# A change to a kernel

A Trainium2 kernel in raw Bass. Each change is traced through the code before it is run; then its result is given, and at the end why.

## The inputs

From the reference program:

~~~python
kernel_name = 'mk_conv_preact_d2_conv_nchw768_32eb48'
~~~

The reference program's inputs, by name, type and shape:

~~~text
x: float32 [2, 768, 64, 64]
L0_conv_in_proj_w: float32 [1536, 768]
L0_conv_conv_w: float32 [1536, 1, 3, 3]
L0_conv_conv_b: float32 [1536]
L0_conv_x_proj_w: float32 [56, 1536]
L0_conv_dt_w: float32 [1, 1536, 48]
L0_conv_dt_b: float32 [1, 1536]
L0_conv_A_log: float32 [1, 1536, 4]
L0_conv_D_param: float32 [1, 1536]
L0_conv_ln_g: float32 [1536]
L0_conv_ln_b: float32 [1536]
L0_conv_out_proj_w: float32 [768, 1536]
L1_conv_W_qkv: float32 [768, 768]
L1_conv_W_out: float32 [768, 768]
L1_conv_temp: float32 [12, 1]
~~~

## The kernel

This version passes the check below. Parts that the changes do not touch are left out, as marked.

~~~python
from contextlib import ExitStack
import concourse.bass as bass
from concourse import mybir
from concourse.alu_op_type import AluOpType as ALU
F32 = mybir.dt.float32
F32R = mybir.dt.float32r
ACT = mybir.ActivationFunctionType
AX = mybir.AxisListType
P = 128
EXPSET = "natural_log_exp_and_others"
SPSET = "softplus"
def wait(eng, sem, value):
    if value > 0:
        eng.wait_ge(sem, value)
# ... lines 15 to 32 left out
def group_norm_scale(vec, pe, act, nc, s, stats, nstat, tmp, psum, quad, eps, scale, bias):
    own, dev, mean_g, var_g = tmp[:, 0:2], tmp[:, 2:3], tmp[:, 3:4], tmp[:, 4:5]
    lg, half = tmp[:, 5:6], tmp[:, 6:7]
    v, p, a = s
    def vector_steps(v0, p0, a0):
        if stats is None:
            nc.vector.tensor_copy(dev, own[:, 0:1]).then_inc(v, 1)
        else:
            nc.vector.bn_aggr(own, stats.rearrange("p n s -> p (n s)")).then_inc(v, 1)
        vec.wait_ge(p, p0 + 1)
        nc.vector.tensor_copy(mean_g, psum[:, 0:1]).then_inc(v, 1)
        vec.wait_ge(v, v0 + 2)
        nc.vector.tensor_sub(dev, own[:, 0:1], mean_g).then_inc(v, 1)
        vec.wait_ge(v, v0 + 3)
        nc.vector.tensor_mul(dev, dev, dev).then_inc(v, 1)
        vec.wait_ge(v, v0 + 4)
        nc.vector.tensor_add(dev, dev, own[:, 1:2]).then_inc(v, 1)
        vec.wait_ge(p, p0 + 2)
        nc.vector.tensor_scalar(var_g, psum[:, 1:2], eps, None, ALU.add).then_inc(v, 1)
        vec.wait_ge(a, a0 + 2)
        nc.vector.tensor_mul(lg, half, half).then_inc(v, 1)
        vec.wait_ge(v, v0 + 7)
        nc.vector.tensor_mul(lg, lg, var_g).then_inc(v, 1)
        vec.wait_ge(v, v0 + 8)
        nc.vector.tensor_scalar(lg, lg, -0.5, 1.5, ALU.mult, ALU.add).then_inc(v, 1)
        vec.wait_ge(v, v0 + 9)
        nc.vector.tensor_mul(scale, lg, half).then_inc(v, 1)
        vec.wait_ge(v, v0 + 10)
        nc.vector.tensor_scalar(bias, mean_g, scale, -1.0, ALU.mult, ALU.mult).then_inc(v, 1)
    def tensor_steps(v0, p0, a0):
        pe.wait_ge(v, v0 + 1)
        nc.tensor.matmul(psum[:, 0:1], quad, own[:, 0:1], start=True, stop=True).then_inc(p, 1)
        pe.wait_ge(v, v0 + 5)
        nc.tensor.matmul(psum[:, 1:2], quad, dev, start=True, stop=True).then_inc(p, 1)
    def scalar_steps(v0, p0, a0):
        act.wait_ge(v, v0 + 6)
        nc.scalar.activation(lg, var_g, ACT.Ln).then_inc(a, 1)
        act.wait_ge(a, a0 + 1)
        nc.scalar.activation(half, lg, ACT.Exp, scale=-0.5).then_inc(a, 1)
    return vector_steps, tensor_steps, scalar_steps
GN_V, GN_P, GN_A = 11, 2, 2
def build(nc, x, win, wout, xpw, dtw, cw, cols, alog, wqkv, wo2, temp, quad_d, pick_d, sel_d, selb_d,
          ident_d, out):
    B, C, H, W = x.shape
    T = H * W
    ROWS = 8
    N = ROWS * W
    CPB = H // ROWS
    NCH = B * CPB
    XT = C // P
    K = win.shape[0]
    NT = NCH * K
    R = dtw.shape[0]
    NS = 4
    PW = W + 2
    XTR = x.rearrange("b (p t) h w -> b p t (h w)", t=XT)
    OUTR = out.rearrange("b (p t) h w -> b p t (h w)", t=XT)
    x1_d = nc.dram_tensor("x1_scratch", [B, P, XT, T], F32).ap()
    woc_d = nc.dram_tensor("wout_scratch", [XT, P, K, P], F32).ap()
    bc_d = nc.dram_tensor("bc_scratch", [NCH, 2 * NS, N], F32).ap()
    q_d = nc.dram_tensor("q_scratch", [B, XT, CPB, P, N], F32).ap()
    with ExitStack() as keep:
        def sbk(name, shape):
            return keep.enter_context(nc.sbuf_tensor(name, shape, F32))
        quad = sbk("quad", [P, P])
        gsc = sbk("gsc", [P, 2 * B])
        gbi = sbk("gbi", [P, 2 * B])
        stats1 = sbk("stats1", [P, CPB * XT, 6])
        sum1 = sbk("sum1", [P, B, CPB * XT])
        sq1 = sbk("sq1", [P, B, CPB * XT])
        gtmp = sbk("gtmp", [P, 12])
# ... lines 104 to 110 left out
def layer0(nc, g):
    (B, C, T, N, ROWS, W, CPB, NCH, XT, K, NT, R, NS, PW) = (
        g[n] for n in "B C T N ROWS W CPB NCH XT K NT R NS PW".split())
    XTR, x1_d, woc_d, bc_d = g["XTR"], g["x1_d"], g["woc_d"], g["bc_d"]
    quad, gsc, gbi, stats1, gtmp = g["quad"], g["gsc"], g["gbi"], g["stats1"], g["gtmp"]
    sum1, sq1 = g["sum1"], g["sq1"]
    DI = K * P
    with ExitStack() as ctx:
        def sb(name, shape):
            return ctx.enter_context(nc.sbuf_tensor(name, shape, F32))
        cwt = sb("conv_w", [P, K, 9])
        colt = sb("cols", [P, 5, K])
        At = sb("A", [P, K * NS])
        xpt = sb("xproj_w", [P, K, 64])
        dtt = sb("dt_w", [64 + R, DI // 2])
        bm = sb("b_m", [P, XT])
        pick = sb("pick", [P, 2])
        ident0 = sb("ident0", [P, P])
        rst = sb("token_rstd", [P, N // P])
        tst = sb("token_stats", [P, 4, N // P])
# ... lines 131 to 241 stand in the diff
        WV = sb("win_v", [P, NW * XT * P + NV * (ROWS + 2) * PW])
        WR = WV[:, 0:NW * XT * P].rearrange("p (s t q) -> p s t q", s=NW, t=XT)
        OR = sb("wout_ring", [P, NO, HALF, P])
# ... lines 245 to 252 stand in the diff
        DL = sb("delta", [P, ND, N])
        DU = sb("du", [P, N])
        SQ = sb("sq", [P, 2, N])
        LS = sb("ln_sums", [P, N])
        CT = sb("conv_part", [P, 2, N])
        RS = sb("ln_rstd", [P, N])
        XD = sb("x_dbl", [P, N])
        JK = ctx.enter_context(nc.sbuf_tensor("sq_out", [P, N], mybir.dt.bfloat16))
        ST = sb("state", [P, K, NS])
        def ps(name, shape):
            return ctx.enter_context(nc.psum_tensor(name, shape, F32))
        p_in, p_cv, p_ln, p_op = (ps("p_" + n, [P, N]) for n in "in cv ln op".split())
        p_dt, p_da = ps("p_dt", [P, 2, N]), ps("p_da", [P, 2, N])
        p_sq, p_y = (p_ln[0:32, :], p_ln[32:64, :]), (p_ln[64:96, :], p_ln[96:P, :])
        def sem(name):
            return ctx.enter_context(nc.semaphore(name))
        s_win = [sem(f"s_win{n}") for n in range(NW)]
        s_wor = [sem(f"s_wor{n}") for n in range(NO)]
        s_xin, s_bw, s_b, s_c = sem("s_xin"), sem("s_bw"), sem("s_b"), [sem("s_c0"), sem("s_c1")]
        s_gv, s_gp, s_ga, s_st = sem("s_gv1"), sem("s_gp1"), sem("s_ga1"), sem("s_st1")
        s_xs = [sem(f"s_xst{n}") for n in range(4)]
        s_xrl = [sem(f"s_xrl{n}") for n in range(NX)]
        s_xrs = [sem(f"s_xrs{n}") for n in range(NX)]
# ... lines 276 to 284 stand in the diff
        NSP = 4
        S_XP, S_LN, S_OP = (12, 13, 14), 31, 31
        S_OV = S_OP + 2
        CL = NCH - 1
# ... lines 289 to 294 stand in the diff
            i = S - lag
            return i if 0 <= i < NT else None
# ... lines 297 to 307 left out
        def half_at(S):
            c, e = divmod(S - S_OP, K)
# ... lines 310 to 312 left out
            return r if not odd and 0 <= r < XT * CL else None
        NPIECE = CPB * XT
# ... lines 315 to 327 stand in the diff
            k = c % CPB
            lo = 0 if c == 0 else (ROWS * k + 1) * W
            hi = T if k == CPB - 1 else (ROWS * (k + 1) + 1) * W
            return lo, hi
        def joint(c):
            return c % CPB == CPB - 1 and c < CL
        def joints(c):
            return max(c, 0) // CPB if not joint(c) else c // CPB + 1
# ... lines 336 to 351 left out
        def rows(ap):
            return ap.rearrange("p (r w) -> p r w", w=W)
        def load_x(eng, c):
            lo, hi = cols_of(c)
            wait(eng, s_inp, K * c)
            eng.dma_start(XN[:, :, 0:hi - lo], XTR[c // CPB, :, :, lo:hi]).then_inc(s_xin, 16)
            if joint(c):
                eng.dma_start(XN[:, :, N - W:N], XTR[c // CPB + 1, :, :, 0:W]).then_inc(s_xin, 16)
        with nc.Block() as block:
            @block.sync
            def _(sp):
                def load_win(i):
                    if i < NT:
                        wait(sp, s_inp, i - NW + 1)
                        sp.dma_start(WR[:, i % NW], g["win"][i % K]).then_inc(s_win[i % NW], 16)
                def load_wout(e):
                    if e < 2 * XT * CL + 4:
                        wait(sp, s_op, e - NO + 1)
                        m, h = divmod(e % (2 * XT), 2)
                        if e >= 2 * XT * CL:
# ... lines 372 to 388 stand in the diff
                    r = out_at(S, S_OV - 1)
                    if r is not None:
                        c, m = divmod(r, XT)
                        b, k = divmod(c, CPB)
                        if r >= NX:
                            sp.wait_ge(s_xrs[r % NX], 16 * (r // NX))
                            sp.wait_ge(s_bn, r - NX + 1)
                        sp.dma_start(XR[:, r % NX, :], XTR[b, :, m, k * N:(k + 1) * N])\
                          .then_inc(s_xrl[r % NX], 16)
                    r = out_at(S, S_OV + 2)
                    if r is not None:
                        c, m = divmod(r, XT)
                        b, k = divmod(c, CPB)
# ... lines 402 to 408 stand in the diff
                        sp.wait_ge(s_xd, c + 1)
                        sp.dma_start(bc_d[c], XD[R:R + 2 * NS, :]).then_inc(s_bw, 16)
                        sp.wait_ge(s_bw, 16 * (c + 1))
                        wait(sp, s_dbu, K * c)
                        sp.dma_start(BB[:].rearrange("p n t -> p (n t)"),
                                     bc_d[c, 0:NS].rearrange("n t -> (n t)").partition_broadcast(P))\
# ... lines 415 to 422 left out
                    if S == NT + 2:
# ... lines 424 to 426 left out
                        for m in range(4):
                            dst = WOA[:, m] if m < 2 else WOB[:, m - 2]
                            sp.dma_start(dst, woc_d[m]).then_inc(s_wol, 16)
                    if S == S_PAIR:
                        sp.wait_ge(s_op, 2 * XT * (CL - 1))
                        for m in range(XT):
                            sp.dma_start(last_x(m), XTR[B - 1, :, m, T - N:T]).then_inc(s_xll, 16)
                for e in range(SLOTS - S_OP + 1, 2 * XT * CL + 4):
                    load_wout(e)
                for r in range(XT * CL, XT * NCH):
                    sp.wait_ge(s_ov, r + 1)
# ... lines 438 to 444 stand in the diff
                    pe.wait_ge(s_xd, i // K + 1)
                    wait(pe, s_delta, i)
                    wait(pe, s_rstd, norms_before(S))
                    for h in range(2):
                        jj = (i % K) // 2
                        nc.tensor.matmul(p_dt[:, h, :], dtt[64 * h:64 * h + R, jj * P:(jj + 1) * P],
# ... lines 451 to 481 stand in the diff
                    pe.wait_ge(s_xe, c + 1)
                    nc.tensor.matmul(p_dt[:, 1, :], fold[:], XD[:], start=True, stop=True).then_inc(s_xf, 1)
                def out_proj(c, m, ks):
# ... lines 485 to 487 left out
                    if ks[0] == 0:
                        wait(pe, s_ov, r)
                    pe.wait_ge(s_wor[e % NO], 16 * (e // NO + 1))
                    for k in ks:
                        last = nc.tensor.matmul(p_op[:], OR[:, e % NO, k - h * HALF, :], ucol(c * K + k),
                                                start=(k == 0), stop=(k == K - 1))
                    if ks[-1] % HALF == HALF - 1:
# ... lines 495 to 501 stand in the diff
                            pe.wait_ge(s_tap, len(TAPS) * NT)
                        else:
                            pe.wait_ge(s_delta, NT)
                            pe.wait_ge(s_rstd, CL)
                    pe.wait_ge(s_y, K * CL + ks[-1] + 1)
                    for k in ks:
                        for m in ms:
                            w = WOA[:, m] if m < 2 else WOB[:, m - 2]
                            last = nc.tensor.matmul(last_bank(m), w[:, k, :], ucol(K * CL + k),
                                                    start=(k == 0), stop=(k == K - 1))
                            if k == K - 1:
                                last.then_inc(s_opl, 1)
                def last_out_proj(m):
                    for h in range(2):
                        e = 2 * XT * CL + 2 * (m - 4) + h
                        pe.wait_ge(s_wor[e % NO], 16 * (e // NO + 1))
                        for k in range(h * HALF, (h + 1) * HALF):
# ... lines 519 to 533 stand in the diff
                    within = new is not None and new >= K
                    inside = new is not None and to_fold is not None
# ... lines 536 to 589 left out
                    for q in range(3):
# ... lines 591 to 596 left out
                        for k in range(4 * q, 4 * q + 4):
                            h = k % 2
                            last = nc.tensor.matmul(p_dt[64 * h:64 * h + 64, 0, :], xpt[:, k, :], ucol(c * K + k),
# ... lines 600 to 608 left out
                pe.wait_ge(s_ov, XT * CL)
                last_out_proj(4)
                last_out_proj(5)
# ... lines 612 to 624 stand in the diff
                        nc.scalar.activation(o, o, ACT.Identity, bias=gbi[:, b + 1:b + 2], scale=gsc[:, b + 1:b + 2])\
                          .then_inc(s_xn, 1)
                def decay(i, n):
                    j = i % K
                    act.wait_ge(s_delta, i + 1)
                    wait(act, s_cm, NS * i + n - 1)
                    nc.scalar.activation(p_da[:, n % 2, :], DL[:, i % ND, :], ACT.Exp,
                                         scale=At[:, j * NS + n:j * NS + n + 1]).then_inc(s_da, 1)
                def keep_state(i, p):
                    act.wait_ge(s_cm, NS * i + 2 * p + 2)
                    nc.scalar.activation(ST[:, i % K, 2 * p:2 * p + 2], p_da[:, :, N - 1], ACT.Copy).then_inc(s_scp, 1)
                def product(i, n):
                    wait(act, s_conv, 2 * (i - 1) + n + 1)
                    nc.scalar.activation(rows(CT[:, n]), win_view(i, 2, 1 + n), ACT.Copy,
                                         scale=cwt[:, i % K, 7 + n:8 + n]).then_inc(s_ct, 1)
                def row_out(i):
# ... lines 641 to 647 stand in the diff
                        act.wait_ge(s_du, i - ND + 1)
                        act.wait_ge(s_da, NS * (i - ND + 1))
                    nc.scalar.activation(DL[:, i % ND, :], p_dt[:, i % 2, :], ACT.Softplus,
                                         bias=dtb[:, i % K:i % K + 1]).then_inc(s_delta, 1)
                def evacuate(i):
                    c, j = divmod(i, K)
                    k = c % CPB
                    wait(act, s_tap, len(TAPS) * (i - NV + 1))
                    wait(act, s_ct, 2 * (i - NV + 1))
                    if c > 0 and k == 0:
                        act.wait_ge(s_hout, houts(i - K))
                        nc.scalar.activation(VS[:, i % NV, 1, 1:1 + W], HA[:, j, 1], ACT.Copy).then_inc(s_hin, 1)
                    if k > 0:
                        act.wait_ge(s_hout, houts(i - K))
                        nc.scalar.activation(VS[:, i % NV, 0:2, 1:1 + W], HA[:, j], ACT.Copy)\
# ... lines 663 to 705 stand in the diff
                        norm1_shift()
                    if S == S_NORM1 + 4:
                        norm1_scale()
                    c = chunk_at(S, S_LN + 2)
                    if c is not None:
                        act.wait_ge(s_rsb, c + 1)
                        wait(act, s_oa, XT * c)
                        nc.scalar.activation(RS[:], norm_bank(c)[:, 1, :], ACT.Copy).then_inc(s_rstd, 1)
# ... lines 714 to 751 left out
                    if c is not None:
                        act.wait_ge(s_xf, c + 1)
                        nc.scalar.activation(XD[:], p_dt[:, 1, :], ACT.Copy).then_inc(s_xd, 1)
                    if S % K == 0 and S < NT:
                        load_norm(S // K)
                    c = chunk_at(S, S_LN + 1)
# ... lines 758 to 764 stand in the diff
                        nc.scalar.preload_act_table_set(SPSET)
                        softplus(pairs[0])
                        softplus(pairs[0] + 1)
                        nc.scalar.preload_act_table_set(EXPSET)
# ... lines 769 to 819 left out
                for r in range(XT * CL, XT * NCH):
                    act.wait_ge(s_ov, r + 1)
                    wait(act, s_bn, r)
                    n = (r % XT) * CPB + CPB - 1
                    nc.scalar.activation(JK[:], last_x(r % XT), ACT.Square, bias=gbi[:, B - 1:B],
# ... lines 825 to 832 stand in the diff
                        gi = G[:, y % NG]
                        pool.wait_ge(s_cm, NS * (y + 1))
                        nc.gpsimd.dma_start(gi[:, 0:2], gi[:, 2:4], accum_op=ALU.add).then_inc(s_ns1[y % NG], 16)
                    b = tile(S, L_CONV + 1)
                    if b is not None:
                        pool.wait_ge(s_ct, 2 * b + 1)
                        pool.wait_ge(s_tap, len(TAPS) * (b + 1))
                        nc.gpsimd.tensor_tensor(ucol(b), ucol(b), CT[:, 0], ALU.add).then_inc(s_conv, 1)
                        pool.wait_ge(s_ct, 2 * b + 2)
                        pool.wait_ge(s_conv, 2 * b + 1)
                        nc.gpsimd.tensor_tensor(ucol(b), ucol(b), CT[:, 1], ALU.add).then_inc(s_conv, 1)
                    if i is not None:
                        pool.wait_ge(s_delta, i + 1)
                        wait(pool, s_dbu, i)
                        nc.gpsimd.tensor_tensor(DU[:], DL[:, i % ND, :], ucol(i), ALU.mult).then_inc(s_du, 1)
                    if i is not None:
                        c = i // K
                        pool.wait_ge(s_du, i + 1)
                        wait(pool, s_y, i - NG + 1)
                        pool.wait_ge(s_b, 16 * (c + 1))
                        nc.gpsimd.tensor_tensor(G[:, i % NG], DU[:].unsqueeze(1).broadcast_to([P, NS, N]),
                                                BB[:], ALU.mult).then_inc(s_dbu, 1)
                    if y is not None:
                        pool.wait_ge(s_ns1[y % NG], 16 * (y // NG + 1))
                        nc.gpsimd.tensor_tensor(gi[:, 0], gi[:, 0], gi[:, 1], ALU.add).then_inc(s_ns2, 1)
                    if y is not None:
                        pool.wait_ge(s_ns2, y + 1)
                        pool.wait_ge(s_skip, y + 1)
                        nc.gpsimd.tensor_tensor(ucol(y), ucol(y), gi[:, 0], ALU.add).then_inc(s_y, 1)
                    i = tile(S, 0)
                    if i is not None:
                        k, j = (i // K) % CPB, i % K
                        if j < NV and k in (0, CPB - 1):
                            wait(pool, s_tap, len(TAPS) * (i - NV + 1))
                            wait(pool, s_ct, 2 * (i - NV + 1))
                            nc.gpsimd.memset(VS[:, i % NV, 0 if k == 0 else ROWS + 1, :], 0.0).then_inc(s_zero, 1)
            @block.vector
            def _(vec):
# ... lines 871 to 881 left out
                def times_c(i, n):
                    vec.wait_ge(s_scan, NS * i + n + 1)
                    vec.wait_ge(s_c[n // 2], 16 * (i // K + 1))
                    nc.vector.tensor_tensor(G[:, i % NG, n], p_da[:, n % 2, :], CB[:, n], ALU.mult).then_inc(s_cm, 1)
                def tap(i, q):
# ... lines 887 to 891 left out
                        vec.wait_ge(s_tap, len(TAPS) * i + q)
# ... lines 893 to 898 stand in the diff
                    nc.vector.scalar_tensor_tensor(rows(dst), win_view(i, dy, dx),
                                                   cwt[:, j, 3 * dy + dx:3 * dy + dx + 1],
                                                   rows(p_cv[:]), ALU.mult, ALU.add).then_inc(s_tap, 1)
                def scale_out(r):
                    vec.wait_ge(s_op, 2 * r + 2)
                    vec.wait_ge(s_rstd, r // XT + 1)
                    nc.vector.tensor_tensor(p_op[:], p_op[:], RS[:], ALU.mult).then_inc(s_oa, 1)
                def residual_add(r):
                    m = r % XT
                    vec.wait_ge(s_oa, r + 1)
                    vec.wait_ge(s_xrl[r % NX], 16 * (r // NX + 1))
                    bb, k = divmod(r // XT, CPB)
# ... lines 911 to 924 stand in the diff
                        scan(a, 1)
# ... lines 926 to 951 left out
                    if c is not None:
# ... lines 953 to 957 left out
                        nc.vector.tensor_scalar(tst[:, 3, :], tcol(c, 5), -0.5, 1.5, ALU.mult, ALU.add)\
                          .then_inc(s_nt, 1)
                        vec.wait_ge(s_nt, 4 * c + 3)
                        nc.vector.tensor_tensor(rst[:], tcol(c, 4), tst[:, 3, :], ALU.mult).then_inc(s_nt, 1)
                    if b is not None:
                        for n in range(3, len(TAPS)):
                            tap(b, n)
# ... lines 965 to 971 stand in the diff
                    nc.vector.tensor_tensor(last_bank(m), last_bank(m), RS[:], ALU.mult).then_inc(s_oa, 1)
                def add_last(r):
# ... lines 974 to 980 stand in the diff
                    scale_last(r)
                    add_last(r)
def layer1(nc, g):
    (B, C, T, N, CPB, XT) = (g[n] for n in "B C T N CPB XT".split())
    x1_d, q_d, OUTR = g["x1_d"], g["q_d"], g["OUTR"]
    quad, gsc, gbi, gtmp = g["quad"], g["gsc"], g["gbi"], g["gtmp"]
    sum1, sq1 = g["sum1"], g["sq1"]
    NH = 12
# ... lines 989 to 992 left out
    with ExitStack() as ctx:
        def sb(name, shape, dtype=F32):
            return ctx.enter_context(nc.sbuf_tensor(name, shape, dtype))
        WX = sb("w_split", [P, XT, XT, 2, P], F32R)
# ... lines 997 to 1000 left out
        RX = sb("x1_ring", [P, NRX, N])
        LT = sb("logits_t", [P, N])
# ... lines 1003 to 1017 left out
        WR = RX[:].rearrange("p s n -> p (s n)")[:, 0:2 * C].rearrange("p (s q o) -> p s q o", s=2, q=XT)
# ... lines 1019 to 1022 left out
        def sem(name):
            return ctx.enter_context(nc.semaphore(name))
# ... lines 1025 to 1654 left out
def kernel(**inputs):
# ... lines 1656 to 1659 left out
    C, DI = 768, 1536
    XT, K = C // P, DI // P
    NH = a["l1_temp"].shape[0]
# ... lines 1663 to 1665 left out
    pick = np.zeros((P, 2, P), np.float32)
# ... lines 1667 to 1694 left out
~~~

## The check

Each version is built for the chip and then run in the instruction-level simulator with its race detector on. The run must end, and the outputs must be finite and agree with the reference within bounds. A version can fail by a data race, a semaphore race, a deadlock, NaN or inf, wrong values, a read of memory that it has not written, or a refusal by the build. The simulator fills memory that was never written with NaN and refuses most reads of bytes that still belong to an earlier tile.

## Change 1, to the kernel above

~~~diff
--- before.py
+++ after.py
@@ -131,111 +131,8 @@
         fold = sb("fold", [P, P])
         ones32 = sb("ones32", [P, 32])
         convb, dtb, Dp, lng, lnb = (colt[:, n, :] for n in range(5))
-        with ExitStack() as c0:
-            NXR = 4
-            xs = c0.enter_context(nc.sbuf_tensor("xstage", [P, NXR, T], F32))
-            stats0 = c0.enter_context(nc.sbuf_tensor("stats0", [P, CPB * XT, 6], F32))
-            wst = c0.enter_context(nc.sbuf_tensor("wstage", [P, K, C], F32))
-            wsg = c0.enter_context(nc.sbuf_tensor("wscaled", [P, K, C], F32))
-            avg = c0.enter_context(nc.sbuf_tensor("avg", [P, P], F32))
-            swap = c0.enter_context(nc.sbuf_tensor("swap", [P, P], F32))
-            pm = c0.enter_context(nc.psum_tensor("pm", [P, 2, 512], F32))
-            pb = c0.enter_context(nc.psum_tensor("pb", [P, 512], F32))
-            pg = c0.enter_context(nc.psum_tensor("pg", [P, 512], F32))
-            s_par = c0.enter_context(nc.semaphore("s_par"))
-            s_wst = c0.enter_context(nc.semaphore("s_wst"))
-            s_xs = [c0.enter_context(nc.semaphore(f"s_xs{n}")) for n in range(NXR)]
-            s_st = c0.enter_context(nc.semaphore("s_st"))
-            s_gv = c0.enter_context(nc.semaphore("s_gv"))
-            s_gp = c0.enter_context(nc.semaphore("s_gp"))
-            s_ga = c0.enter_context(nc.semaphore("s_ga"))
-            s_set = c0.enter_context(nc.semaphore("s_set"))
-            s_wsg = c0.enter_context(nc.semaphore("s_wsg"))
-            s_cm = c0.enter_context(nc.semaphore("s_colmean"))
-            s_bmp = c0.enter_context(nc.semaphore("s_bmp"))
-            s_cen = c0.enter_context(nc.semaphore("s_cen"))
-            s_wod = c0.enter_context(nc.semaphore("s_wod"))
-            s_A = c0.enter_context(nc.semaphore("s_A"))
-            H2 = C // 2
-            dtw2 = g["dtw"].rearrange("r (j two p) -> two r j p", two=2, p=P)
-            params = [(cwt[:], g["cw"]), (colt[:], g["cols"]), (At[:], g["alog"]),
-                      (dtt[0:R, :].rearrange("r (j p) -> r j p", p=P), dtw2[0]),
-                      (dtt[64:64 + R, :].rearrange("r (j p) -> r j p", p=P), dtw2[1]),
-                      (quad[:], g["quad_d"]), (fold[:], g["ident_d"]), (ident0[:], g["ident_d"]),
-                      (swap[0:64, :], g["ident_d"][64:P, :]), (swap[64:P, :], g["ident_d"][0:64, :])]
-            NB = T // 512
-            with nc.Block() as block:
-                @block.sync
-                def _(sp):
-                    for dst, src in params:
-                        sp.dma_start(dst, src).then_inc(s_par, 16)
-                    sp.wait_ge(s_set, 4)
-                    sp.dma_start(xpt[:, :, 0:R + 2 * NS], g["xpw"]).then_inc(s_par, 16)
-                    sp.dma_start(wst[:], g["wout"]).then_inc(s_wst, 16)
-                    for t in range(XT):
-                        wait(sp, s_st, NB * (t - NXR + 1))
-                        sp.dma_start(xs[:, t % NXR, :], XTR[0, :, t, :]).then_inc(s_xs[t % NXR], 16)
-                    sp.wait_ge(s_cen, 2 * K)
-                    for m in range(XT):
-                        sp.dma_start(woc_d[m], wsg[:, :, m * P:(m + 1) * P]).then_inc(s_wod, 16)
-                    sp.wait_ge(s_wod, 16 * XT)
-                norm_vector, norm_tensor, norm_scalar = group_norm_scale(
-                    nc.vector, nc.tensor, nc.scalar, nc, (s_gv, s_gp, s_ga), stats0, NB * XT, gtmp, pg, quad[:],
-                    1e-5, gsc[:, 0:1], gbi[:, 0:1])
-                @block.vector
-                def _(vec):
-                    nc.vector.memset(avg[:], 1.0 / DI).then_inc(s_set, 1)
-                    nc.vector.memset(ones32[:], 1.0).then_inc(s_set, 1)
-                    nc.vector.memset(pick[0:64, 0:1], 0.0)
-                    nc.vector.memset(pick[0:64, 1:2], 1.0 / (32 * DI))
-                    nc.vector.memset(pick[64:P, 0:1], 1.0 / (32 * DI))
-                    nc.vector.memset(pick[64:P, 1:2], 0.0).then_inc(s_set, 1)
-                    nc.vector.memset(xpt[:], 0.0).then_inc(s_set, 1)
-                    for t in range(XT):
-                        if t == XT - 2:
-                            vec.wait_ge(s_cm, 2)
-                            vec.wait_ge(s_wsg, K)
-                            for k in range(K):
-                                for h in range(2):
-                                    o = wsg[:, k, h * H2:(h + 1) * H2]
-                                    nc.vector.tensor_sub(o, o, pm[:, h, 0:H2]).then_inc(s_cen, 1)
-                        vec.wait_ge(s_xs[t % NXR], 16 * (t // NXR + 1))
-                        for q in range(NB):
-                            nc.vector.bn_stats(stats0[:, t * NB + q, :],
-                                               xs[:, t % NXR, q * 512:(q + 1) * 512]).then_inc(s_st, 1)
-                    vec.wait_ge(s_par, 16 * (len(params) + 1))
-                    nc.vector.tensor_add(fold[:], fold[:], swap[:]).then_inc(s_set, 1)
-                    vec.wait_ge(s_st, NB * XT)
-                    norm_vector(0, 0, 0)
-                    vec.wait_ge(s_bmp, 1)
-                    nc.vector.tensor_copy(bm[:], pb[:, 0:XT]).then_inc(s_set, 1)
-                @block.scalar
-                def _(act):
-                    nc.scalar.preload_act_table_set(EXPSET)
-                    act.wait_ge(s_par, 16 * (len(params) + 1))
-                    nc.scalar.activation(At[:], At[:], ACT.Exp).then_inc(s_A, 1)
-                    act.wait_ge(s_A, 1)
-                    nc.scalar.mul(At[:], At[:], -1.0).then_inc(s_A, 1)
-                    act.wait_ge(s_wst, 16)
-                    for k in range(K):
-                        nc.scalar.activation(wsg[:, k, :], wst[:, k, :], ACT.Copy,
-                                             scale=lng[:, k:k + 1]).then_inc(s_wsg, 1)
-                    norm_scalar(0, 0, 0)
-                @block.tensor
-                def _(pe):
-                    pe.wait_ge(s_set, 1)
-                    pe.wait_ge(s_wsg, K)
-                    for h in range(2):
-                        for k in range(K):
-                            last = nc.tensor.matmul(pm[:, h, 0:H2], avg[:], wsg[:, k, h * H2:(h + 1) * H2],
-                                                    start=(k == 0), stop=(k == K - 1))
-                        last.then_inc(s_cm, 1)
-                    for m in range(XT):
-                        for k in range(K):
-                            last = nc.tensor.matmul(pb[:, m:m + 1], wst[:, k, m * P:(m + 1) * P],
-                                                    lnb[:, k:k + 1], start=(k == 0), stop=(k == K - 1))
-                    last.then_inc(s_bmp, 1)
-                    norm_tensor(0, 0, 0)
+        H2 = C // 2
+        NB = T // 512
         NW, NO, NV, NX, NG, ND = 2, 2, 3, 2, 3, 5
         NU = 3 * K + 4
         HALF = K // 2
@@ -245,8 +142,8 @@
         VS = WV[:, NW * XT * P:].rearrange("p (s r w) -> p s r w", s=NV, r=ROWS + 2)
         HA = sb("halo", [P, K, 2, W])
         UY = sb("uy", [P, NU, N])
-        BB = sb("B_bc", [P, NS, N])
-        CB = sb("C_bc", [P, NS, N])
+        BC = sb("bc", [P, 2 * NS, N])
+        BB, CB = BC[:, 0:NS, :], BC[:, NS:2 * NS, :]
         XN = sb("xn", [P, XT, N + W])
         XR = sb("x_res", [P, NX, N])
         G = sb("g_ring", [P, NG, NS, N])
@@ -276,9 +173,9 @@
         (s_xn, s_inp, s_row, s_rowev, s_vev, s_hin, s_hout, s_tap0, s_tap, s_silu, s_xp, s_xd, s_dt,
          s_delta, s_du, s_dbu, s_da, s_scan, s_scp, s_cm, s_skip,
          s_ns2, s_y, s_sq, s_ln, s_ls, s_rsb, s_e2, s_var, s_vare, s_lv, s_rs0, s_nt,
-         s_rstd, s_op, s_ov, s_bn, s_pad, s_zero, s_oa, s_xe, s_xf, s_ct, s_conv) = (sem("q_" + n) for n in (
+         s_rstd, s_op, s_ov, s_bn, s_zero, s_oa, s_xe, s_xf, s_ct, s_conv) = (sem("q_" + n) for n in (
              "xn inp row rowev vev hin hout tap0 tap silu xp xd dt delta du dbu da "
-             "scan scp cm skip ns2 y sq ln ls rsb e2 var vare lv rs0 nt rstd op ov bn pad "
+             "scan scp cm skip ns2 y sq ln ls rsb e2 var vare lv rs0 nt rstd op ov bn "
              "zero oa xe xf ct conv").split())
         s_ns1 = [sem(f"q_ns1_{n}") for n in range(NG)]
         L_CONV, S_SP, L_CH, L_SCAN, L_Y, L_SQ = 2, 15, 16, 17, 18, 19
@@ -289,6 +186,23 @@
         S_PAIR = K * CL + L_SQ
         SLOTS = K * CL + S_LN + 3
         s_wol, s_opl, s_xll, s_xsl = sem("q_wol"), sem("q_opl"), sem("q_xll"), sem("q_xsl")
+        s_set = sem("q_set")
+        WT = UY[:, 18:36, :].rearrange("p c n -> p (c n)").rearrange("p (k m) -> p k m", k=K)
+        WSTORE = woc_d.rearrange("m p k q -> p k m q")
+        XRAW = G[:].rearrange("p g s n -> p (g s) n")
+        swap, lngd = XD[:, 0:P], XD[:, P:P + K]
+        dtw2 = g["dtw"].rearrange("r (j two p) -> two r j p", two=2, p=P)
+        params = [(At[:], g["alog"]), (cwt[:], g["cw"]), (quad[:], g["quad_d"]), (fold[:], g["ident_d"]), (ident0[:], g["ident_d"]),
+                  (swap[0:64, :], g["ident_d"][64:P, :]), (swap[64:P, :], g["ident_d"][0:64, :]),
+                  (dtt[0:R, :].rearrange("r (j p) -> r j p", p=P), dtw2[0]),
+                  (dtt[64:64 + R, :].rearrange("r (j p) -> r j p", p=P), dtw2[1])]
+        PAR = 16 * (len(params) + 1)
+        WIN = 32
+        WST = WIN + 16 * K
+        SET_X, SET_C, SET_L, SET_F, SET_B = 1, 6, 7, 8, 9
+        S_CEN = 3
+        BM, PM = 1, 3
+        NX0 = XT - 1
         WOA = XN[:].rearrange("p t n -> p (t n)")[:, 0:2 * K * P].rearrange("p (m k q) -> p m k q", m=2, k=K)
         WOB = WV[:, 0:2 * K * P].rearrange("p (m k q) -> p m k q", m=2, k=K)
         def tile(S, lag):
@@ -315,13 +229,24 @@
         S_NORM1 = NPIECE // 2 + 1
         def stage(n):
             return UY[:, NU - 4 + n % 4, :]
+        def stage0(t):
+            return (UY[:, 0:8, :], UY[:, 8:16, :], XRAW[:, 0:8, :], BC[:])[t % 4]
+        def xs_count(n):
+            return n // 4 + 1 + (2 if n % 4 < XT - 4 else 1)
+        def bank_in(i):
+            return p_op if i < 2 * K and i % 2 else p_in
+        def same_bank(i):
+            return i - 2 if i <= 2 * K else i - 1
+        norm0_vector, norm0_tensor, norm0_scalar = group_norm_scale(
+            nc.vector, nc.tensor, nc.scalar, nc, (s_gv, s_gp, s_ga), stats1[:], CPB * XT, gtmp, p_op, quad[:],
+            1e-5, gsc[:, 0:1], gbi[:, 0:1])
         def houts(i):
             return max(min(i + 1, NT - K), 0)
         def hins(i):
             return max(i + 1 - K, 0)
         def zeros(i):
             b, r = divmod(i, CPB * K)
-            return 2 * NV * b + min(r + 1, NV) + min(max(r + 1 - (CPB - 1) * K, 0), NV)
+            return 1 + 2 * NV * b + min(r + 1, NV) + min(max(r + 1 - (CPB - 1) * K, 0), NV)
         def first_rows(i):
             return min(i + 1, K)
         def cols_of(c):
@@ -372,17 +297,36 @@
                             m += XT - 2
                         sp.dma_start(OR[:, e % NO], woc_d[m, :, h * HALF:(h + 1) * HALF, :])\
                           .then_inc(s_wor[e % NO], 16)
+                sp.dma_start(colt[:], g["cols"]).then_inc(s_wol, 16)
+                sp.dma_start(WT, g["wout"]).then_inc(s_wol, 16)
+                sp.dma_start(stage0(0).rearrange("p c n -> p (c n)"), XTR[0, :, 0, :]).then_inc(s_xs[0], 16)
+                for dst, src in params:
+                    sp.dma_start(dst, src).then_inc(s_xll, 16)
+                sp.wait_ge(s_set, SET_X)
+                sp.dma_start(xpt[:, :, 0:R + 2 * NS], g["xpw"]).then_inc(s_xll, 16)
+                for t in range(1, XT):
+                    wait(sp, s_st, NB * (t - 3))
+                    sp.dma_start(stage0(t).rearrange("p c n -> p (c n)"), XTR[0, :, t, :]).then_inc(s_xs[t % 4], 16)
+                load_x(sp, 0)
                 for i in range(NW - 1):
                     load_win(i)
-                load_wout(0)
+                lo, hi = cols_of(1)
+                sp.wait_ge(s_st, 3 * NB)
+                sp.dma_start(XRAW[:, 0:XT, 0:hi - lo], XTR[0, :, :, lo:hi]).then_inc(s_xsl, 16)
                 for S in range(SLOTS):
-                    if S == 0:
-                        load_x(sp, 0)
                     load_win(S + NW - 1)
+                    if 0 <= S - S_CEN - 1 < K:
+                        k = S - S_CEN - 1
+                        sp.wait_ge(s_set, SET_B + 2 * (k + 1))
+                        sp.dma_start(WSTORE[:, k], WT[:, k, :].rearrange("p (m q) -> p m q", q=P)).then_inc(s_wol, 16)
+                    if S == S_OP - 1:
+                        sp.wait_ge(s_wol, WST)
+                        load_wout(0)
                     for n in (2 * S, 2 * S + 1):
                         if n < NPIECE:
                             t, k = divmod(n, CPB)
-                            wait(sp, s_st, n - 3)
+                            if n > 3:
+                                sp.wait_ge(s_st, NPIECE + n - 3)
                             sp.dma_start(stage(n), XTR[1, :, t, k * N:(k + 1) * N]).then_inc(s_xs[n % 4], 16)
                     if S >= S_OP:
                         load_wout(S - S_OP + 1)
@@ -402,7 +346,7 @@
                         sp.wait_ge(s_ov, r + 1)
                         sp.dma_start(x1_d[b, :, m, k * N:(k + 1) * N], XR[:, r % NX, :])\
                           .then_inc(s_xrs[r % NX], 16)
-                    if S % K == K - 1 and S < NT - 1:
+                    if S % K == K - 1 and K <= S < NT - 1:
                         load_x(sp, (S + 1) // K)
                     c = chunk_at(S, S_XP[2] + 1)
                     if c is not None:
@@ -438,7 +382,7 @@
                     sp.dma_start(x1_d[B - 1, :, r % XT, T - N:T], last_x(r % XT)).then_inc(s_xsl, 16)
                 for n in range(NX):
                     sp.wait_ge(s_xrs[n], 16 * ((XT * CL - n + NX - 1) // NX))
-                sp.wait_ge(s_xsl, 16 * XT)
+                sp.wait_ge(s_xsl, 16 + 16 * XT)
             @block.tensor
             def _(pe):
                 def delta_pair(i, S):
@@ -451,31 +395,28 @@
                                          XD[64 * h:64 * h + R, :], start=True, stop=True).then_inc(s_dt, 1)
                 def first_row(i):
                     pe.wait_ge(s_win[i % NW], 16 * (i // NW + 1))
-                    pe.wait_ge(s_xn, 1)
-                    wait(pe, s_vev, i)
-                    wait(pe, s_hout, houts(i - 1))
+                    wait(pe, s_rowev, i)
                     for t in range(XT):
-                        last = nc.tensor.matmul(p_in[:, 0:W], WR[:, i % NW, t, :], XN[:, t, 0:W],
+                        if i == 0:
+                            pe.wait_ge(s_xn, t + 1)
+                        last = nc.tensor.matmul(p_ln[:, 0:W], WR[:, i % NW, t, :], XN[:, t, 0:W],
                                                 start=(t == 0), stop=(t == XT - 1))
                     last.then_inc(s_row, 1)
                 def in_proj(i, fold_of, pair_of, S):
                     c, j = divmod(i, K)
                     lo, hi = cols_of(c)
                     pe.wait_ge(s_win[i % NW], 16 * (i // NW + 1))
-                    pe.wait_ge(s_xn, c + 1 + joints(c))
-                    wait(pe, s_vev, i)
-                    wait(pe, s_hout, houts(i - 1))
-                    off = 0
-                    if c == 0:
-                        off = W
-                        pe.wait_ge(s_rowev, first_rows(i))
+                    pe.wait_ge(s_xn, NX0 + c + 1 + joints(c))
+                    wait(pe, s_vev, same_bank(i) + 1)
+                    wait(pe, s_hout, houts(same_bank(i)))
+                    off = W if c == 0 else 0
                     n = N if joint(c) else hi - lo - off
                     for t in range(XT):
                         if t == 1 and fold_of is not None:
                             fold_xproj(fold_of)
                         if t == 3 and pair_of is not None:
                             delta_pair(pair_of, S)
-                        last = nc.tensor.matmul(p_in[:, 0:n], WR[:, i % NW, t, :], XN[:, t, off:off + n],
+                        last = nc.tensor.matmul(bank_in(i)[:, 0:n], WR[:, i % NW, t, :], XN[:, t, off:off + n],
                                                 start=(t == 0), stop=(t == XT - 1))
                     last.then_inc(s_inp, 1)
                 def fold_xproj(c):
@@ -495,7 +436,7 @@
                         last.then_inc(s_op, 1)
                 def last_products(ms, ks):
                     if ks[0] == 0:
-                        pe.wait_ge(s_wol, 16 * 4)
+                        pe.wait_ge(s_wol, WST + 16 * 4)
                         if ms[0] == 0:
                             pe.wait_ge(s_vev, NT)
                             pe.wait_ge(s_hout, houts(NT - 1))
@@ -519,15 +460,30 @@
                             last = nc.tensor.matmul(last_bank(m), OR[:, e % NO, k - h * HALF, :], ucol(K * CL + k),
                                                     start=(k == 0), stop=(k == K - 1))
                         last.then_inc(s_op, 1)
+                pe.wait_ge(s_wol, WIN)
+                for m in range(XT):
+                    for k in range(K):
+                        last = nc.tensor.matmul(p_dt[:, 1, m:m + 1], WT[:, k, m * P:(m + 1) * P], lnb[:, k:k + 1],
+                                                start=(k == 0), stop=(k == K - 1))
+                last.then_inc(s_opl, 1)
+                pe.wait_ge(s_set, SET_L)
+                for h in range(2):
+                    for k in range(K):
+                        last = nc.tensor.matmul(p_da[:, h, 0:H2], lngd[:, k:k + 1].broadcast_to([P, P]),
+                                                WT[:, k, h * H2:(h + 1) * H2], start=(k == 0), stop=(k == K - 1))
+                    last.then_inc(s_opl, 1)
+                pe.wait_ge(s_xll, PAR)
+                norm0_tensor(0, 0, 0)
+                pe.wait_ge(s_set, SET_F)
                 for S in range(SLOTS):
                     if S == S_NORM1 + 1:
-                        pe.wait_ge(s_gv, 1)
+                        pe.wait_ge(s_gv, GN_V + 1)
                         nc.tensor.matmul(p_op[:, 0:1], quad[:], gtmp[:, 0:1], start=True, stop=True).then_inc(s_gp, 1)
                     if S == S_NORM1 + 3:
-                        pe.wait_ge(s_ga, 4)
+                        pe.wait_ge(s_ga, GN_A + 4)
                         nc.tensor.matmul(p_op[:, 1:2], quad[:], gtmp[:, 2:3], start=True, stop=True).then_inc(s_gp, 1)
                     if S == S_OP:
-                        pe.wait_ge(s_ga, 13)
+                        pe.wait_ge(s_ga, GN_A + 13)
                     pairs = pairs_at(S)
                     new = tile(S, 0)
                     to_fold = chunk_at(S, S_XP[2] + 1)
@@ -612,13 +568,31 @@
             @block.scalar
             def _(act):
                 nc.scalar.preload_act_table_set(EXPSET)
-                act.wait_ge(s_pad, 1)
+                act.wait_ge(s_zero, 1)
+                act.wait_ge(s_wol, WIN)
+                act.wait_ge(s_xll, PAR)
+                nc.scalar.activation(At[:], At[:], ACT.Exp).then_inc(s_lv, 1)
+                act.wait_ge(s_lv, 1)
+                nc.scalar.mul(At[:], At[:], -1.0).then_inc(s_lv, 1)
+                act.wait_ge(s_lv, 2)
+                norm0_scalar(0, 0, 0)
+                act.wait_ge(s_gv, GN_V)
                 def load_norm(c):
                     lo, hi = cols_of(c)
-                    act.wait_ge(s_xin, 16 * (c + 1 + joints(c)))
                     b = c // CPB
                     o = XN[:, :, 0:hi - lo]
-                    nc.scalar.activation(o, o, ACT.Identity, bias=gbi[:, b:b + 1], scale=gsc[:, b:b + 1])\
+                    if c == 0:
+                        act.wait_ge(s_xin, 16)
+                        for t in range(XT):
+                            nc.scalar.activation(o[:, t], o[:, t], ACT.Identity, bias=gbi[:, 0:1], scale=gsc[:, 0:1])\
+                              .then_inc(s_xn, 1)
+                        return
+                    if c == 1:
+                        act.wait_ge(s_xsl, 16)
+                        act.wait_ge(s_inp, K)
+                    else:
+                        act.wait_ge(s_xin, 16 * (c + joints(c)))
+                    nc.scalar.activation(o, XRAW[:, 0:XT, 0:hi - lo] if c == 1 else o, ACT.Identity, bias=gbi[:, b:b + 1], scale=gsc[:, b:b + 1])\
                       .then_inc(s_xn, 1)
                     if joint(c):
                         o = XN[:, :, N - W:N]
@@ -641,7 +615,7 @@
                     wait(act, s_tap, len(TAPS) * (i - NV + 1))
                     wait(act, s_ct, 2 * (i - NV + 1))
                     act.wait_ge(s_row, first_rows(i))
-                    nc.scalar.activation(VS[:, i % NV, 1, 1:1 + W], p_in[:, 0:W], ACT.Copy).then_inc(s_rowev, 1)
+                    nc.scalar.activation(VS[:, i % NV, 1, 1:1 + W], p_ln[:, 0:W], ACT.Copy).then_inc(s_rowev, 1)
                 def softplus(i):
                     act.wait_ge(s_dt, i + 1)
                     if i >= ND:
@@ -663,43 +637,43 @@
                           .then_inc(s_hin, 1)
                     act.wait_ge(s_inp, i + 1)
                     nr = ROWS - 1 if k == CPB - 1 else ROWS
-                    nc.scalar.activation(VS[:, i % NV, 2:2 + nr, 1:1 + W], rows(p_in[:, 0:nr * W]), ACT.Copy)\
+                    nc.scalar.activation(VS[:, i % NV, 2:2 + nr, 1:1 + W], rows(bank_in(i)[:, 0:nr * W]), ACT.Copy)\
                       .then_inc(s_vev, 1)
                     if k < CPB - 1:
                         wait(act, s_hin, hins(i))
-                        nc.scalar.activation(HA[:, j], rows(p_in[:, N - 2 * W:N]), ACT.Copy).then_inc(s_hout, 1)
+                        nc.scalar.activation(HA[:, j], rows(bank_in(i)[:, N - 2 * W:N]), ACT.Copy).then_inc(s_hout, 1)
                     elif c < CL:
                         wait(act, s_hin, hins(i))
-                        nc.scalar.activation(HA[:, j, 1], p_in[:, N - W:N], ACT.Copy).then_inc(s_hout, 1)
+                        nc.scalar.activation(HA[:, j, 1], bank_in(i)[:, N - W:N], ACT.Copy).then_inc(s_hout, 1)
                 def norm1_shift():
                     own_m, own_v, dev, mean = gtmp[:, 0:1], gtmp[:, 1:2], gtmp[:, 2:3], gtmp[:, 3:4]
-                    act.wait_ge(s_gp, 1)
+                    act.wait_ge(s_gp, GN_P + 1)
                     nc.scalar.activation(mean, p_op[:, 0:1], ACT.Copy).then_inc(s_ga, 1)
                     nc.scalar.activation(dev, p_op[:, 0:1], ACT.Identity, bias=own_m, scale=-1.0).then_inc(s_ga, 1)
-                    act.wait_ge(s_ga, 2)
+                    act.wait_ge(s_ga, GN_A + 2)
                     nc.scalar.activation(gtmp[:, 7:8], dev, ACT.Square).then_inc(s_ga, 1)
-                    act.wait_ge(s_ga, 3)
+                    act.wait_ge(s_ga, GN_A + 3)
                     nc.scalar.activation(dev, gtmp[:, 7:8], ACT.Identity, bias=own_v).then_inc(s_ga, 1)
                 def norm1_scale():
                     mean, var, lg, half, t = (gtmp[:, n:n + 1] for n in range(3, 8))
                     scale, bias = gsc[:, 1:2], gbi[:, 1:2]
-                    act.wait_ge(s_gp, 2)
+                    act.wait_ge(s_gp, GN_P + 2)
                     nc.scalar.activation(var, p_op[:, 1:2], ACT.Copy, bias=1e-5).then_inc(s_ga, 1)
-                    act.wait_ge(s_ga, 5)
+                    act.wait_ge(s_ga, GN_A + 5)
                     nc.scalar.activation(lg, var, ACT.Ln).then_inc(s_ga, 1)
-                    act.wait_ge(s_ga, 6)
+                    act.wait_ge(s_ga, GN_A + 6)
                     nc.scalar.activation(half, lg, ACT.Exp, scale=-0.5).then_inc(s_ga, 1)
-                    act.wait_ge(s_ga, 7)
+                    act.wait_ge(s_ga, GN_A + 7)
                     nc.scalar.activation(t, half, ACT.Square).then_inc(s_ga, 1)
-                    act.wait_ge(s_ga, 8)
+                    act.wait_ge(s_ga, GN_A + 8)
                     nc.scalar.activation(lg, t, ACT.Copy, scale=var).then_inc(s_ga, 1)
-                    act.wait_ge(s_ga, 9)
+                    act.wait_ge(s_ga, GN_A + 9)
                     nc.scalar.activation(t, lg, ACT.Copy, bias=1.5, scale=-0.5).then_inc(s_ga, 1)
-                    act.wait_ge(s_ga, 10)
+                    act.wait_ge(s_ga, GN_A + 10)
                     nc.scalar.activation(scale, t, ACT.Copy, scale=half).then_inc(s_ga, 1)
-                    act.wait_ge(s_ga, 11)
+                    act.wait_ge(s_ga, GN_A + 11)
                     nc.scalar.activation(t, mean, ACT.Copy, scale=scale).then_inc(s_ga, 1)
-                    act.wait_ge(s_ga, 12)
+                    act.wait_ge(s_ga, GN_A + 12)
                     nc.scalar.activation(bias, t, ACT.Copy, scale=-1.0).then_inc(s_ga, 1)
                 for S in range(SLOTS):
                     if S == S_NORM1 + 2:
@@ -758,7 +732,7 @@
                     if c is not None:
                         act.wait_ge(s_vare, c + 1)
                         nc.scalar.activation(tcol(c, 4), tst[:, 2, :], ACT.Ln).then_inc(s_lv, 1)
-                        act.wait_ge(s_lv, c + 1)
+                        act.wait_ge(s_lv, c + 3)
                         nc.scalar.activation(tcol(c, 4), tcol(c, 4), ACT.Exp, scale=-0.5).then_inc(s_rs0, 1)
                     pairs = pairs_at(S)
                     if len(pairs) == 1 and S % 4 == 1:
@@ -825,8 +799,8 @@
                                          scale=gsc[:, B - 1:B], accum_out=sq1[:, B - 1, n:n + 1]).then_inc(s_bn, 1)
             @block.gpsimd
             def _(pool):
-                nc.gpsimd.memset(VS, 0.0).then_inc(s_pad, 1)
-                pool.wait_ge(s_pad, 1)
+                nc.gpsimd.memset(VS, 0.0).then_inc(s_zero, 1)
+                pool.wait_ge(s_zero, 1)
                 for S in range(SLOTS):
                     y, i = tile(S, L_Y), tile(S, L_CH)
                     if y is not None:
@@ -893,6 +867,8 @@
                     dst = p_cv[:]
                     if q == len(TAPS) - 1:
                         dst = ucol(i)
+                        if i == 18:
+                            vec.wait_ge(s_wol, WST)
                         if i >= NU:
                             cf, jf = divmod(i - NU, K)
                             vec.wait_ge(s_op, 2 * XT * cf + 2 * XT - (1 if jf < HALF else 0))
@@ -911,14 +887,40 @@
                     nc.vector.scalar_tensor_tensor(XR[:, r % NX, :], p_op[:], bm[:, m:m + 1], XR[:, r % NX, :],
                                                    ALU.add, ALU.add,
                                                    accum_out=sum1[:, bb, m * CPB + k:m * CPB + k + 1]).then_inc(s_ov, 1)
+                nc.vector.memset(xpt[:], 0.0).then_inc(s_set, 1)
+                nc.vector.memset(ones32[:], 1.0).then_inc(s_set, 1)
+                nc.vector.memset(pick[0:64, 0:1], 0.0).then_inc(s_set, 1)
+                nc.vector.memset(pick[0:64, 1:2], 1.0 / (32 * DI)).then_inc(s_set, 1)
+                nc.vector.memset(pick[64:P, 0:1], 1.0 / (32 * DI)).then_inc(s_set, 1)
+                nc.vector.memset(pick[64:P, 1:2], 0.0).then_inc(s_set, 1)
+                vec.wait_ge(s_wol, WIN)
+                nc.vector.tensor_scalar(lngd, lng, 1.0 / DI, None, ALU.mult).then_inc(s_set, 1)
+                for t in range(XT):
+                    vec.wait_ge(s_xs[t % 4], 16 * (t // 4 + 1))
+                    for q in range(NB):
+                        nc.vector.bn_stats(stats1[:, t * NB + q, :], stage0(t)[:, q, :]).then_inc(s_st, 1)
+                    if t == XT - 2:
+                        vec.wait_ge(s_xll, PAR)
+                        nc.vector.tensor_add(fold[:], fold[:], swap).then_inc(s_set, 1)
+                        vec.wait_ge(s_opl, BM)
+                        nc.vector.tensor_copy(bm[:], p_dt[:, 1, 0:XT]).then_inc(s_set, 1)
+                vec.wait_ge(s_st, NPIECE)
+                norm0_vector(0, 0, 0)
                 for S in range(SLOTS):
                     for n in (2 * S - 2, 2 * S - 1):
                         if 0 <= n < NPIECE:
-                            vec.wait_ge(s_xs[n % 4], 16 * (n // 4 + 1))
+                            vec.wait_ge(s_xs[n % 4], 16 * xs_count(n))
                             nc.vector.bn_stats(stats1[:, n, :], stage(n)).then_inc(s_st, 1)
                     if S == S_NORM1:
-                        vec.wait_ge(s_st, NPIECE)
+                        vec.wait_ge(s_st, 2 * NPIECE)
                         nc.vector.bn_aggr(gtmp[:, 0:2], stats1[:].rearrange("p n s -> p (n s)")).then_inc(s_gv, 1)
+                    if 0 <= S - S_CEN < K:
+                        k = S - S_CEN
+                        vec.wait_ge(s_opl, PM)
+                        for h in range(2):
+                            o = WT[:, k, h * H2:(h + 1) * H2]
+                            nc.vector.scalar_tensor_tensor(o, o, lng[:, k:k + 1], p_da[:, h, 0:H2],
+                                                           ALU.mult, ALU.subtract).then_inc(s_set, 1)
                     a, b, r = tile(S, L_SCAN), tile(S, L_CONV), out_at(S, S_OV)
                     if a is not None:
                         scan(a, 0)
@@ -965,7 +967,7 @@
                 def scale_last(r):
                     m = r % XT
                     if m < 4:
-                        vec.wait_ge(s_opl, 2 * (m // 2) + m % 2 + 1)
+                        vec.wait_ge(s_opl, PM + 2 * (m // 2) + m % 2 + 1)
                     else:
                         vec.wait_ge(s_op, 2 * XT * CL + 2 * (m - 4) + 2)
                     vec.wait_ge(s_rstd, NCH)
@@ -974,7 +976,7 @@
                     m = r % XT
                     n = m * CPB + CPB - 1
                     vec.wait_ge(s_oa, r + 1)
-                    vec.wait_ge(s_xll, 16 * XT)
+                    vec.wait_ge(s_xll, PAR + 16 * XT)
                     nc.vector.scalar_tensor_tensor(last_x(m), last_bank(m), bm[:, m:m + 1], last_x(m), ALU.add, ALU.add,
                                                    accum_out=sum1[:, B - 1, n:n + 1]).then_inc(s_ov, 1)
                 for r in range(XT * CL, XT * NCH):
~~~

### Trace

1. Hunks in order.
   - Prologue block removed: `xs`, `wst`, `wsg`, `avg`, `pm`, `pb`, `pg` and its semaphores go; `H2`, `NB` stay.
   - `BB`, `CB` become halves of `BC`.
   - `s_pad` goes.
   - New `s_set`, `WT` (UY 18:36), `XRAW` (over G), `swap`/`lngd` (over XD), `params` and count constants.
   - `stage0`, `xs_count`, `bank_in`, `same_bank`, norm0 on `p_op`, `zeros` + 1.
   - Sync: parameter loads, tiles on `s_xs[t % 4]`, chunk 1 into `XRAW`, stores of `WT`, changed `s_st` counts.
   - Tensor: `first_row` into `p_ln`, `in_proj` into `bank_in`, bias and column-mean matmuls in `p_dt`, `p_da`.
   - Scalar: At, norm0, per-tile `load_norm(0)`, offsets on `s_ga`, `s_gp`, `s_lv`.
   - Pool: `s_zero` replaces `s_pad`. Vector: memsets, bn_stats, centring, offsets.

2. Sizes. `stage0` views 8 UY slots of N as one T row, so CPB = 8; `stage0(t)[:, q, :]` stands where 512 columns stood, so N = 512, W = 64, NB = 8, NPIECE = 48. K = 12, XT = 6, NU = 40. `WT` is 12·768 = 9216 floats = 18 slots. `stage(n)` is slots 36 to 39, beside it. `BC` equals BB + CB in bytes, and the removed tensors only free space.

3. `s_set`. xpt 1, ones32 2, four pick memsets 6, `lngd` 7, fold 8, bm 9, then two per k. These equal `SET_X`, `SET_L`, `SET_F`, `SET_B + 2 * (k + 1)`. Sync stores k at S = k + 4 after the vector centres it at S = k + 3. No cycle: the vector at S = 3 needs stage pieces 4 and 5, which sync issues at S = 2.

4. `s_wol`, `s_xll`, `s_xsl`. Columns and `WT` give 32 = `WIN`, waited as a total. Twelve stores give 224 = `WST`, then 64 more. Nine parameters and xpw give 160 = `PAR`, also a total. Chunk 1 gives 16 on `s_xsl`; the last stores make 16 + 96. None of these waits asks for a part of what is in flight.

5. UY reuse. Does a conv output overwrite `WT` before its store? The first is tile 18, and `if i == 18: vec.wait_ge(s_wol, WST)` closes it; tiles 19 to 35 follow on that queue.

6. `XRAW`. Tile 2 sits there; `sp.wait_ge(s_st, 3 * NB)` = 24 precedes chunk 1's load. Does the pool write G before `load_norm(1)` reads? G at S = 16 waits `s_delta`, from `s_dt`, from a matmul inside `in_proj(15)`, after `pe.wait_ge(s_xn, ...)` asks 5 + 2 = 7, and 7 is load_norm(1). Closed.

7. PSUM. bm's six groups in `p_dt[:, 1]` finish one by one; `start` clears bits, not data, as the Trainium skill's PSUM page has it, so earlier columns remain readable. Column means use the two `p_da` banks. Could `decay` write `p_da` before centring k = 11 at S = 14? `evacuate(15)` waits for the taps of tiles 0 to 12, and tile 12's taps follow that centring on the vector queue. `decay` for tile 0 needs `s_delta` 1, from S = 15; its call line is left out.
   `in_proj(24)` takes p_in, last held by 22 (`i - 2`), and `in_proj(25)` asks for 24. Norm1's matmul on p_op at S = 26 follows `in_proj(25)`, whose wait of `s_vev` 25 covers evacuate(23). `first_row` has p_ln to itself until the squares, L_SQ = 19.

8. Operands. `lngd[:, k:k + 1].broadcast_to([P, P])` repeats one column of the stationary operand, stepping along the free dimension only; each output row is the sum over p of lng/DI times WT. With `ALU.mult, ALU.subtract` this gives WT·lng minus the mean, as before. swap is read by the vector after `s_xll` PAR; XD is written later, after xproj.

9. Counters. Norm0 uses 11 on `s_gv`, 2 on `s_gp`, 2 on `s_ga`; the offsets match. `s_lv` gains 2 and the wait becomes c + 3. `s_xin` loses chunk 1, hence `16 * (c + joints(c))` for c ≥ 2, and sync skips chunk 1 by `K <= S`. `s_zero` starts at 1, as `zeros` counts.

10. `s_xs`. Increments on `s_xs[0]`: tile 0, tile 4, then piece 0. On `s_xs[1]`: tile 1, tile 5, piece 1. The final counts agree: `xs_count(0)` = 0 + 1 + 2 = 3, waited as 48.
    The question is whether piece 0 can be in flight beside tile 4. Vector waits `vec.wait_ge(s_xs[t % 4], 16 * (t // 4 + 1))`, so tile 4 needs `s_xs[0]` at 32.

11. Sync by hand. Tile 4 issues at `s_st` ≥ 8, tile 5 at ≥ 16. `load_x(sp, 0)` and `load_win(0)` have waits of 0 or less. Then `s_st` ≥ 24 and chunk 1's load. At S = 0, `load_win(1)` waits `s_inp` 0, so nothing; the store and `S_OP` branches are off. Pieces 0 and 1 meet `if n > 3`, so they have no wait and issue at once.
    `s_st` = 24 means only tiles 0 to 2 are consumed. The vector has not necessarily passed tile 3, let alone the wait for tile 4.

12. Does anything else order them? All are sync DMAs. The Trainium skill's DMA page states that completion is not FIFO per issuing engine, and that two DMAs in flight on one semaphore let a wait pass before the first has landed. With tile 0's 16 there, `s_xs[0]` ≥ 32 can be met by a mixture of tile 4's and piece 0's increments while tile 4 is partly unwritten. The vector would then read `stage0(4)` = UY 0:8 early. The same holds for `s_xs[1]` with tile 5 and piece 1.

13. Do pieces 2 and 3 share it? At S = 1 `load_win(2)` waits `s_inp` 1, which follows norm0 and so all tile waits. They are ordered. For n = 4, 5 the wait is `NPIECE + n - 3` = 49, 50, so slot and semaphore are free. The fault is confined to pieces 0 and 1.

14. Weighing. Values, space, operands and the other counts hold. The remaining fault is the sharing of `s_xs[0]` and `s_xs[1]` between the last two first-batch tiles and the first two second-batch pieces. Missing order is a property of the code on every schedule, though a lucky schedule still reads right data. With the race detector on, the forecast is a semaphore race at the vector's wait for tile 4; the dependent early read of UY comes after it.

Verdict before the run: it fails with a semaphore race (chance of passing: 27 in 100).

### Result

The version failed with a semaphore race.

~~~text
SemaphoreRace: DVE (I-20283) waits for semaphore $113 s_xst0 >= 32, which can be met by SP (I-70) (incremented it to 32) and also by SP (I-78) (incremented it to 48): on hardware the wait may pass after either.
~~~

## Trying a fix

Steps 10 to 12 already found this fault: the vector's wait for tile 4, `s_xst0 >= 32`, can be met by SP I-70 (tile 4, to 32) or SP I-78 (piece 0, to 48). Tile 5 and piece 1 share `s_xs[1]` likewise. The pieces must be held until the vector has consumed both tiles.

~~~diff
--- before.py
+++ after.py
@@ -326,6 +326,5 @@
                         if n < NPIECE:
                             t, k = divmod(n, CPB)
-                            if n > 3:
-                                sp.wait_ge(s_st, NPIECE + n - 3)
+                            sp.wait_ge(s_st, NPIECE + max(n - 3, 0))
                             sp.dma_start(stage(n), XTR[1, :, t, k * N:(k + 1) * N]).then_inc(s_xs[n % 4], 16)
                     if S >= S_OP:
~~~

Pieces 0 to 3 now wait for `s_st` 48, which the vector reaches only after its waits for tiles 4 and 5, so their increments are ordered behind those waits. No cycle arises: every DMA that the vector needs for 48 is issued earlier on sync, and the tensor engine's bias matmuls need only `s_wol` at `WIN`. Counts and space stay as they were. The remaining risk is a second fault in left-out lines, hidden by this early stop. Chance of passing: 77 in 100.

The patched version passed the check.

The run confirms that the program ends with values in bounds and no race reported; the patched version was not run on a chip. The patch cures the sharing for pieces 0 and 1. `s_st` 33 for piece 0 and 41 for piece 1 would have been enough, so 48 asks for more order than the fault needs. Pieces 2 and 3 were already ordered through `load_win(2)`; for them it changes nothing needed.

## Why change 1 failed

Where DMAs raise a semaphore by 16 each, as here, an increment that a wait did not count is safe only when it is ordered after the wait, or after the increments that the wait counted; the pieces' increments had neither order. The rule on shared DMA semaphores stands in the Trainium skill's DMA page, which reports an early pass seen on trn2 in another program, so a chip could read part of tile 4 stale (not run here). In the first kernel the tiles had their own semaphores, in a separate block that ended first.

The trace in hindsight. The forecast was right. Step 11 decided it, by finding the last order that sync has before pieces 0 and 1, and step 12 drew the consequence from the DMA page. The counts of steps 10 and 13 hold on recount. Step 6's "a matmul inside `in_proj(15)`" and step 7's timing of `s_delta` rest on left-out lines. The first run settles the wait on `s_xs[0]`; the twin on `s_xs[1]` is not in its message, and the patched version orders it too.

To carry over. When a merged prologue reuses a later loop's DMA semaphores, check that each of the loop's first DMAs on such a semaphore is ordered after every earlier wait on it, or after the increments that this wait counts, since one issuing queue does not order completions.
